# A change to a kernel

A Trainium2 kernel in Tile for eight cores. Each change is traced through the code before it is run; then its result is given, and at the end why.

## The inputs

From the reference program:

~~~python
kernel_name = 'mk_seq_postln_d1_jaxref_r8_e930ce'
~~~

The reference program's inputs, by name, type and shape, before any split over the cores:

~~~text
L0_attn_hidden_states: bfloat16 [32, 256, 128]
L0_attn_x_proj_mu: bfloat16 [128]
L0_attn_xl_w1: bfloat16 [32, 128]
L0_attn_xl_w2: bfloat16 [160, 32]
L0_attn_xl_b2: bfloat16 [160]
L0_attn_x_out_w: bfloat16 [128, 160]
L0_attn_x_bias: bfloat16 [5, 128]
L0_attn_r_w: bfloat16 [64, 128]
L0_attn_w_w1: bfloat16 [64, 128]
L0_attn_w_w2: bfloat16 [64, 64]
L0_attn_w_b: bfloat16 [64]
L0_attn_k_w: bfloat16 [64, 128]
L0_attn_v_w: bfloat16 [128, 128]
L0_attn_g_w: bfloat16 [128, 128]
L0_attn_bonus: bfloat16 [4, 16]
L0_attn_gn_weight: bfloat16 [128]
L0_attn_gn_bias: bfloat16 [128]
L0_attn_o_w: bfloat16 [128, 128]
L0_ffn_router_w: bfloat16 [128, 16]
L0_ffn_expert_bias: bfloat16 [16]
L0_ffn_shared_w1: bfloat16 [1, 128, 512]
L0_ffn_shared_b1: bfloat16 [1, 512]
L0_ffn_shared_w2: bfloat16 [1, 512, 128]
L0_ffn_shared_b2: bfloat16 [1, 128]
L0_ffn_routed_w1: bfloat16 [16, 128, 512]
L0_ffn_routed_b1: bfloat16 [16, 512]
L0_ffn_routed_w2: bfloat16 [16, 512, 128]
L0_ffn_routed_b2: bfloat16 [16, 128]
~~~

## The kernel

This version passes the check below. Parts that the changes do not touch are left out, as marked.

~~~python
import numpy as np
import concourse.bass as bass
from concourse import mybir
from concourse.libnrt import PhysicalAddress, get_dma_mask_from_physical, logical_to_physical_core_id
ACT = mybir.ActivationFunctionType
OP = mybir.AluOpType
F32 = mybir.dt.float32
BF = mybir.dt.bfloat16
I32 = mybir.dt.int32
AXL = mybir.AxisListType.X
NE = 16
D = 5
NS = NE + D
def input_shard_spec():
    return {"L0_attn_hidden_states": (("core_a", "core_b", "hbm"), None, None)}
def kernel(tc, ins, outs):
    nc = tc.nc
    A = {k.replace("L0_attn_", "a_").replace("L0_ffn_", "f_"): v for k, v in ins.items()}
    out = outs[0]
    V, S, T, P = nc.vector, nc.scalar, nc.tensor, nc.gpsimd
    from contextlib import ExitStack
    with ExitStack() as es:
        const = es.enter_context(tc.sbuf_pool(name="const", bufs=1))
        wk1 = es.enter_context(tc.sbuf_pool(name="wk1", bufs=1))
# ... lines 25 to 29 left out
        cur = [0]
        def bank(name):
            return psum.tile([128, 512], F32, name=name, tag=f"bank{cur[0]}")
        def bankb(name):
            return psum.tile([128, 1024], BF, name=name, tag=f"bank{cur[0]}")
# ... lines 35 to 64 left out
        xt = const.tile([128, 8, 128], BF, name="xt")
        ct = const.tile([128, cols], BF, name="ct")
        cid = const.tile([128, 128], BF, name="cid")
        wn_a = const.tile([128, 128], BF, name="wn_a")
        wn_l = const.tile([32, 128], BF, name="wn_l")
        wn_w = const.tile([64, 128], BF, name="wn_w")
        wn_c = const.tile([128, 160], BF, name="wn_c")
        wn_d = const.tile([128, 32], BF, name="wn_d")
        wn_e = const.tile([32, 32], BF, name="wn_e")
        w2n = const.tile([64, 64], BF, name="w2n")
        wn_v = const.tile([128, 128], BF, name="wn_v")
        wn_g = const.tile([128, 128], BF, name="wn_g")
        wn_o = const.tile([128, 128], BF, name="wn_o")
        vr = const.tile([8, 128], BF, name="vr")
        vs = const.tile([8, 128], BF, name="vs")
        vb1 = const.tile([68, 128], BF, name="vb1")
        rw = const.tile([128, NE], BF, name="rw")
        b2r = const.tile([NE + 1, 128], BF, name="b2r")
        w1 = const.tile([128, NE + 1, 512], BF, name="w1")
        w2 = const.tile([128, NE + 1, 4, 128], BF, name="w2")
        every = const.tile([128, 8, 1024], BF, name="every")
# ... lines 86 to 88 left out
        SP = nc.sync
        SP.dma_start(out=xt[:, 0:4, :], in_=xv[:, 0:4, :])
        S.dma_start(out=cid[:], in_=cdram[:, 0:128])
        SP.dma_start(out=wn_l[:], in_=A["a_xl_w1"][:, :])
        S.dma_start(out=vr[0:1, :], in_=A["a_x_proj_mu"][:].unsqueeze(0))
        P.dma_start(out=vr[1:6, :], in_=A["a_x_bias"][:, :])
        SP.dma_start(out=wn_d[:], in_=A["a_xl_w2"][0:128, :])
        S.dma_start(out=vr[6:7, :], in_=A["a_xl_b2"][0:128].unsqueeze(0))
        SP.dma_start(out=wn_e[:], in_=A["a_xl_w2"][128:160, :])
        S.dma_start(out=vr[7:8, 0:32], in_=A["a_xl_b2"][128:160].unsqueeze(0))
        SP.dma_start(out=xt[:, 4:8, :], in_=xv[:, 4:8, :])
        P.dma_start(out=vs[2:3, :], in_=A["a_gn_weight"][:].unsqueeze(0))
        P.dma_start(out=vs[3:4, :], in_=A["a_gn_bias"][:].unsqueeze(0))
        P.dma_start(out=vs[4:5, 0:NE], in_=A["f_expert_bias"][:].unsqueeze(0))
        SP.dma_start(out=wn_c[:], in_=A["a_x_out_w"][:, :])
        S.dma_start(out=vs[0:1, :].rearrange("p (b k) -> p b k", b=2), in_=A["a_w_b"][:].unsqueeze(0).unsqueeze(0).broadcast_to([1, 2, 64]))
        S.dma_start(out=vs[1:2, :].rearrange("p (b k) -> p b k", b=2), in_=A["a_bonus"].rearrange("h k -> (h k)").unsqueeze(0).unsqueeze(0).broadcast_to([1, 2, 64]))
# ... lines 106 to 113 left out
        SP.dma_start(out=rw[:], in_=A["f_router_w"][:, :])
        SP.dma_start(out=b2r[0:NE, :], in_=A["f_routed_b2"][:, :])
        SP.dma_start(out=b2r[NE : NE + 1, :], in_=A["f_shared_b2"][:, :])
        SP.dma_start(out=vb1[0:64, :], in_=A["f_routed_b1"].rearrange("e (k p) -> (e k) p", p=128))
        SP.dma_start(out=vb1[64:68, :], in_=A["f_shared_b1"].rearrange("e (k p) -> (e k) p", p=128))
# ... lines 119 to 127 left out
        iot = const.tile([128, 512], F16, name="iot")
        SP.dma_start(out=iot[:], in_=idram[:, :])
        ident = cid
        def ctv(k_):
            o_, n_ = off[k_]
            return ct[:, o_ : o_ + n_]
        hmb = ctv("hmb")
        mhalf = const.tile([128, 8], F32, name="mhalf")
        P.memset(mhalf[:], -0.5)
        zer = const.tile([128, 256], F32, name="zer")
        P.memset(zer[:], 0.0)
        warm = const.tile([128, 256], BF, name="warm")
# ... lines 140 to 144 left out
        def transposed(src, rows, cols_, name):
            ps = bankb("ps_" + name)
            T.transpose(out=ps[0:cols_, 0:rows], in_=src, identity=ident[0:rows, 0:rows])
            return ps
        xl1 = const.tile([128, 2, 32], BF, name="xl1")
        vec = const.tile([128, 8], F32, name="vec")
        ves = const.tile([128, 8], F32, name="ves")
        xl2 = const.tile([32, 160], BF, name="xl2")
        xo = const.tile([128, 128], BF, name="xo")
        xo4 = const.tile([32, 128], BF, name="xo4")
        wb = const.tile([128, 64], BF, name="wb")
        ww2 = const.tile([64, 64], BF, name="ww2")
        wrk = const.tile([128, 128], BF, name="wrk")
        hm = const.tile([128, 4], F32, name="hm")
        wv = const.tile([128, 128], BF, name="wv")
        wg = const.tile([128, 128], BF, name="wg")
        wo = const.tile([128, 128], BF, name="wo")
        gbc = const.tile([128, 256], BF, name="gbc")
        ebc = const.tile([128, NE], F32, name="ebc")
        iota16 = const.tile([128, NE], F32, name="iota16")
        vb = const.tile([128, 68], F32, name="vb")
        vb2 = const.tile([128, NE + 1, 8], F32, name="vb2")
        xna = const.tile([128, 8, 128], BF, name="xna")
        xTa = const.tile([128, 1024], BF, name="xTa")
        mifa = const.tile([128, 8, 2], F32, name="mifa")
        wtsa = const.tile([128, 8, 2], F32, name="wtsa")
        oh = const.tile([128, 8, 2, NE], BF, name="oh")
        mm = const.tile([128, 8, NE], BF, name="mm")
        cb = const.tile([128, 8, NE + 1], BF, name="cb")
        comb = const.tile([128, 8, NE + 1], F32, name="comb")
        cT = const.tile([NE + 1, 1024], BF, name="cT")
        b2s = const.tile([NE + 1, 128], BF, name="b2s")
        rk = const.tile([128, 8, 2], F32, name="rk")
        sls = const.tile([128, 8, 2], F32, name="sls")
        slo = const.tile([128, 8, 2], F32, name="slo")
        zb = const.tile([128, 256], BF, name="zb")
        P.memset(zb[:], 0.0)
        V.memset(cb[:, :, NE : NE + 1], 1.0)
        V.memset(comb[:, :, NE : NE + 1], 1.0)
        def prep_xl():
            ps = transposed(wn_l[:], 32, 128, "wl")
            S.copy(out=xl1[:, 0, :], in_=ps[:, 0:32])
            ps = transposed(vr[:], 8, 128, "vec")
            V.tensor_copy(vec[:], ps[:, 0:8])
            V.tensor_scalar(out=xl1[:, 1, :], in0=xl1[:, 0, :], scalar1=vec[:, 0:1], scalar2=None, op0=OP.mult)
        def prep_x0():
            ps = transposed(wn_d[:], 128, 32, "wd0")
            V.tensor_copy(xl2[:, 0:128], ps[0:32, 0:128])
            ps = transposed(wn_e[:], 32, 32, "wd1")
            V.tensor_copy(xl2[:, 128:160], ps[0:32, 0:32])
        def prep_mu():
            ps = transposed(wn_c[:, 0:128], 128, 128, "wc0")
            V.tensor_copy(xo[:], ps[:, 0:128])
            ps = transposed(wn_c[:, 128:160], 128, 32, "wc1")
            V.tensor_copy(xo4[:], ps[0:32, 0:128])
        def prep_w():
            ps = transposed(vs[:], 8, 128, "ves")
            S.copy(out=ves[:], in_=ps[:, 0:8])
            ps = transposed(wn_w[:], 64, 128, "wb")
            S.copy(out=wb[:], in_=ps[:, 0:64])
            ps = transposed(w2n[:], 64, 64, "w2n")
            S.copy(out=ww2[:], in_=ps[0:64, 0:64])
        def prep_rk():
            ps = transposed(wn_a[:], 128, 128, "wa")
            S.copy(out=wrk[:], in_=ps[:, 0:128])
            P.tensor_tensor(out=hm[:], in0=hmb[:, 0:4], in1=hmb[:, 4:8], op=OP.add)
        def prep_v():
            psf = bank("ps_v")
            T.matmul(psf[:, 0:128], lhsT=wn_v[:], rhs=ctv("cen"), start=True, stop=True)
            S.copy(out=wv[:], in_=psf[:, 0:128])
            ps = transposed(wn_g[:], 128, 128, "wg")
            S.copy(out=wg[:], in_=ps[:, 0:128])
        def prep_bc():
            psf = bank("ps_bc")
            selv = ctv("sel").rearrange("p (u c) -> p u c", u=3)
            for u in range(3):
                T.matmul(psf[:, 128 * u : 128 * u + 128], lhsT=selv[0:8, u, :], rhs=vs[:], start=True, stop=True)
            S.activation(out=gbc[:], in_=psf[:, 0:256], func=ACT.Copy, scale=0.5)
            S.copy(out=ebc[:], in_=psf[:, 256 : 256 + NE])
            P.tensor_copy(iota16[:], ctv("iota"))
        def prep_o():
            ps = transposed(wn_o[:], 128, 128, "wo")
            S.copy(out=wo[:], in_=ps[:, 0:128])
            ps = transposed(vb1[:], 68, 128, "vb1")
            S.copy(out=vb[:], in_=ps[:, 0:68])
        LV = (128, 64, 32, 16, 8, 4, 2, 1)
        hT = const.tile([128, 4, 257], BF, name="hT")
        V.memset(hT[:, :, 0:1], 0.0)
        osb = const.tile([128, 8, 128], BF, name="osb")
        Kz = [const.tile([128, 2, 2, 64], BF, name=f"Kz{g}") for g in range(2)]
        Rz = [const.tile([128, 4, 2, 2, 64], BF, name=f"Rz{g}") for g in range(2)]
# ... lines 236 to 239 left out
        Lp = [const.tile([128, 257], F32, name=f"Lp{g}") for g in range(2)]
        def attention(g):
            work = wkA[g]
            pst = bankb("ps_hT")
            for i in range(4):
                T.transpose(out=pst[:, 128 * i : 128 * i + 128], in_=xt[:, 4 * g + i, :], identity=ident[:])
            V.tensor_copy(hT[:, 2 * g : 2 * g + 2, 1:257], pst[:, 0:512].rearrange("p (b t) -> p b t", b=2))
            h = hT[:, 2 * g : 2 * g + 2, 1:257]
            hc = work.tile([128, 512], BF, name="hc")
            P.tensor_copy(hc[:].rearrange("p (b t) -> p b t", b=2), h)
            yield
            dl = work.tile([128, 2, 256], BF, name="dl")
# ... lines 252 to 255 left out
            ps = bank("ps_xl")
            T.matmul(ps[0:32, :], lhsT=xl1[:, 0, :], rhs=h, start=True, stop=False)
            T.matmul(ps[0:32, :], lhsT=xl1[:, 1, :], rhs=dl[:], start=False, stop=True)
            t1 = work.tile([32, 512], BF, name="t1", tag="t1")
            yield
            S.activation(out=t1[:], in_=ps[0:32, :], func=ACT.Tanh)
            yield
            if g == 0:
# ... lines 264 to 266 left out
            x1 = work.tile([128, 512], BF, name="x1", tag="x1")
            yield
            S.activation(out=x1[:], in_=ps[:], func=ACT.Tanh, bias=vec[:, 6:7])
            yield
            ps = bank("ps_x04")
            T.matmul(ps[0:32, :], lhsT=xl2[:, 128:160], rhs=t1[:], start=True, stop=True)
            x14 = work.tile([32, 512], BF, name="x14", tag="x14")
            S.activation(out=x14[:], in_=ps[0:32, :], func=ACT.Tanh, bias=vec[0:32, 7:8])
            yield
            if g == 0:
                prep_mu()
            dm = []
            for n in range(5):
# ... lines 280 to 285 left out
                d = work.tile([128, 2, 256], BF, name=f"dm{n}")
                df = d[:].rearrange("p b t -> p (b t)")
                if n >= 3:
                    mu_ = work.tile([128, 512], BF, name=f"mu{n}")
# ... lines 290 to 302 left out
            tw = work.tile([64, 2, 256], BF, name="tw", tag="tw")
# ... lines 304 to 309 left out
            ew = work.tile([128, 256], F32, name="ew")
            yield
            S.activation(out=ew[:], in_=ps[:, 0:256], func=ACT.Exp, bias=ves[:, 0:1])
            lw = work.tile([128, 256], F32, name="lw")
# ... lines 314 to 316 left out
            L = Lp[g]
# ... lines 318 to 331 left out
            kb = work.tile([128, 256], BF, name="kb")
            S.copy(out=kb[:], in_=psk[:, 0:256])
            rb = work.tile([128, 256], BF, name="rb")
            S.copy(out=rb[:], in_=psr[:, 0:256])
            yield
            r4 = work.tile([128, 4, 256], BF, name="r4")
            for hh in range(4):
                V.tensor_scalar(out=r4[:, hh, :], in0=rb[:], scalar1=hm[:, hh : hh + 1], scalar2=None, op0=OP.mult)
            rkb = work.tile([128, 256], BF, name="rkb")
# ... lines 341 to 350 left out
            vv = work.tile([128, 4, 4, 32], BF, name="vv")
# ... lines 352 to 359 left out
            tg = work.tile([128, 512], BF, name="tg")
            S.activation(out=tg[:], in_=ps[:], func=ACT.Tanh, scale=0.5)
            yield
            sg = work.tile([128, 4, 128], BF, name="sg")
# ... lines 364 to 366 left out
            sgw = work.tile([128, 4, 128], BF, name="sgw")
            P.tensor_tensor(out=sgw[:], in0=sg[:], in1=gbc[:, 0:128].unsqueeze(1).broadcast_to([128, 4, 128]), op=OP.mult)
            sgb = work.tile([128, 4, 128], BF, name="sgb")
# ... lines 370 to 375 left out
            cc = work.tile([128, 2, 8], F32, name="cc")
            V.tensor_copy(cc[:].rearrange("p a b -> p (a b)"), psc[:, 0:16])
            vc = work.tile([128, 4, 4, 32], BF, name="vc")
# ... lines 379 to 387 left out
            for grp_i, grp in enumerate(((128, 64, 32), (16, 8, 4, 2))):
                D = work.tile([128, len(grp), 2, 128], F32, name=f"D{grp_i}", tag=f"tD{grp_i}")
# ... lines 390 to 398 left out
                E = work.tile([128, len(grp), 2, 128], BF, name=f"E{grp_i}", tag=f"tE{grp_i}")
                S.activation(out=E[:].rearrange("p u k c -> p (u k c)"), in_=D[:].rearrange("p u k c -> p (u k c)"), func=ACT.Exp)
                yield
                for u, m in enumerate(grp):
# ... lines 403 to 407 left out
                    else:
                        Kc[m] = work.tile([128, 128], BF, name=f"Kc{m}")
                        Rc[m] = work.tile([128, 4, 128], BF, name=f"Rc{m}")
# ... lines 411 to 417 left out
            Aoff = work.tile([128, 2, 4, 128], BF, name="Aoff", tag="tE1")
            Adg = work.tile([128, 4, 4, 128], BF, name="Adg", tag="tD1")
            kodd = kb[:].rearrange("p (n h) -> p n h", h=2)
            rodd = r4[:].rearrange("p a (n h) -> p a n h", h=2)
            for b2 in range(2):
                R = slice(64 * b2, 64 * b2 + 64)
# ... lines 424 to 431 left out
                M2 = work.tile([128, 4, 128], BF, name=f"M2{b2}")
# ... lines 433 to 451 left out
                for d in range(2):
                    pv = psA[d][:].rearrange("p (a b) -> p a b", a=4)
                    for q in range(2):
                        Q = slice(64 * d + 32 * q, 64 * d + 32 * q + 32)
# ... lines 456 to 463 left out
            pso = bank("ps_o")
            T.matmul(pso[:], lhsT=ident[:], rhs=vc[:].rearrange("p a b c -> p (a b c)"), start=True, stop=False, skip_group_check=True)
            for b2 in range(2):
                for d in range(2):
                    i = 2 * b2 + d
                    for hh in range(4):
                        dst = pso[:, 128 * i + 32 * hh : 128 * i + 32 * hh + 32]
                        if d == 1:
                            T.matmul(dst, lhsT=Aoff[:, b2, hh, :], rhs=vv[:, 2 * b2, hh, :], start=False, stop=False, skip_group_check=True)
                        T.matmul(dst, lhsT=Adg[:, i, hh, :], rhs=vv[:, i, hh, :], start=False, stop=(i == 3 and hh == 3), skip_group_check=True)
            yield
            sq = work.tile([128, 16, 32], F32, name="sq", tag="tD0")
            S.activation(out=sq[:].rearrange("p a b -> p (a b)"), in_=pso[:], func=ACT.Square, scale=float(1.0 / np.sqrt(32.0)))
            yield
            var = work.tile([128, 16], F32, name="var")
            V.tensor_reduce(out=var[:], in_=sq[:], axis=AXL, op=OP.add)
            V.tensor_scalar(out=var[:], in0=var[:], scalar1=1e-5, scalar2=None, op0=OP.add)
            y = work.tile([128, 16], F32, name=f"nry{g}")
            yi = work.tile([128, 16], I32, name="nryi")
            V.tensor_scalar(out=yi[:], in0=var[:].bitcast(I32), scalar1=1, scalar2=None, op0=OP.logical_shift_right)
            V.tensor_scalar(out=y[:].bitcast(I32), in0=yi[:], scalar1=-1.0, scalar2=float(0x5F3759DF), op0=OP.mult, op1=OP.add)
            for it in range(2):
                yield
                ta = work.tile([128, 16], F32, name=f"nra{it}")
                V.scalar_tensor_tensor(out=ta[:], in0=y[:], scalar=-0.5, in1=y[:], op0=OP.mult, op1=OP.mult)
                yield
                tb2 = work.tile([128, 16], F32, name=f"nrb{it}")
                V.tensor_mul(tb2[:], ta[:], var[:])
                y2 = work.tile([128, 16], F32, name=f"nry_{it}")
                V.scalar_tensor_tensor(out=y2[:], in0=tb2[:], scalar=1.5, in1=y[:], op0=OP.add, op1=OP.mult)
                y = y2
            yield
            on = work.tile([128, 16, 32], BF, name="on", tag="t1")
            V.tensor_tensor(out=on[:], in0=pso[:].rearrange("p (a b) -> p a b", b=32), in1=y[:].unsqueeze(2).broadcast_to([128, 16, 32]), op=OP.mult)
            yield
            on2 = work.tile([128, 512], BF, name="on2", tag="x1")
            V.tensor_mul(on2[:], on[:].rearrange("p a b -> p (a b)"), sgw[:].rearrange("p a b -> p (a b)"))
            yield
            on3 = work.tile([128, 4, 128], BF, name="on3", tag="x14")
            V.tensor_add(on3[:].rearrange("p a b -> p (a b)"), on2[:], sgb[:].rearrange("p a b -> p (a b)"))
            yield
            pst = bankb("ps_oT")
            for i in range(4):
                T.transpose(out=pst[:, 128 * i : 128 * i + 128], in_=on3[:, i, :], identity=ident[:])
            yield
            oT = work.tile([128, 512], BF, name="oT", tag="tw")
            S.copy(out=oT[:], in_=pst[:, 0:512])
            yield
            psy = bank("ps_y")
            for i in range(4):
                T.matmul(psy[:, 128 * i : 128 * i + 128], lhsT=oT[:].rearrange("p (t i) -> p t i", i=4)[:, :, i], rhs=wo[:], start=True, stop=False)
                T.matmul(psy[:, 128 * i : 128 * i + 128], lhsT=hc[:].rearrange("p (t i) -> p t i", i=4)[:, :, i], rhs=ident[:], start=False, stop=True)
            yield
            xn = xna[:, 4 * g : 4 * g + 4, :]
            layernorm([psy[:, 128 * i : 128 * i + 128] for i in range(4)], [xna[:, 4 * g + i, :] for i in range(4)], work)
            yield
            pst = bankb("ps_xT")
            for i in range(4):
                T.transpose(out=pst[:, 128 * i : 128 * i + 128], in_=xn[:, i, :], identity=ident[:])
            yield
            V.tensor_copy(xTa[:, 512 * g : 512 * g + 512], pst[:, 0:512])
        def rsqrt(src, n, eps, pool, tag):
            t = [pool.tile([128, n], F32, name=f"nr{tag}_{q}") for q in range(9)]
            ti = pool.tile([128, n], I32, name=f"nri{tag}")
            V.tensor_scalar(out=t[0][:], in0=src, scalar1=eps, scalar2=None, op0=OP.add)
            V.tensor_scalar(out=ti[:], in0=t[0][:].bitcast(I32), scalar1=1, scalar2=None, op0=OP.logical_shift_right)
            V.tensor_scalar(out=t[1][:].bitcast(I32), in0=ti[:], scalar1=-1.0, scalar2=float(0x5F3759DF), op0=OP.mult, op1=OP.add)
            y = t[1]
            for it in range(2):
                a_, b_, c_ = t[2 + 3 * it : 5 + 3 * it]
                V.scalar_tensor_tensor(out=a_[:], in0=y[:], scalar=-0.5, in1=y[:], op0=OP.mult, op1=OP.mult)
                V.tensor_mul(b_[:], a_[:], t[0][:])
                V.scalar_tensor_tensor(out=c_[:], in0=b_[:], scalar=1.5, in1=y[:], op0=OP.add, op1=OP.mult)
                y = c_
            return y
        def layernorm(src, dst, pool):
            n = len(src)
            st = pool.tile([128, n, 6], F32, name="ln_st")
            mv = pool.tile([128, n, 2], F32, name="ln_mv")
# ... lines 543 to 546 left out
            rs = pool.tile([128, n], F32, name="ln_rs")
            t = pool.tile([128, n], F32, name="ln_t")
            V.tensor_scalar(out=t[:], in0=mv[:, :, 1], scalar1=1e-5, scalar2=None, op0=OP.add)
            P.tensor_tensor(out=rs[:], in0=t[:], in1=mhalf[:, 0:n], op=OP.pow)
            for i in range(n):
                V.tensor_scalar(out=dst[i], in0=src[i], scalar1=mv[:, i, 0:1], scalar2=rs[:, i : i + 1], op0=OP.subtract, op1=OP.mult)
        def prep_moe():
            V.tensor_copy(vb2[:, :, 0:4], vb[:].rearrange("p (e k) -> p e k", k=4))
            V.tensor_scalar(out=vb2[:, :, 4:8], in0=vb[:].rearrange("p (e k) -> p e k", k=4), scalar1=-1.0, scalar2=None, op0=OP.mult)
            z = big.tile([128, NE, 2, NE], BF, name="zb1")
            dg = ctv("dg").rearrange("p (a b) -> p a b", a=NE)
            for k in range(2):
                V.tensor_tensor(out=z[:, :, k, :], in0=dg, in1=vb2[:, 0:NE, 2 + k : 3 + k].broadcast_to([128, NE, NE]), op=OP.mult)
            ps = bank("ps_b2")
            for e in range(NE):
                for k in range(2):
                    T.matmul(ps[0:NE, 0:128], lhsT=z[:, e, k, :], rhs=w2[:, e, 2 + k, :], start=(e == 0 and k == 0), stop=(e == NE - 1 and k == 1))
            V.tensor_copy(b2s[:], b2r[:])
            V.tensor_tensor(out=b2s[0:NE, :], in0=ps[0:NE, 0:128], in1=b2r[0:NE, :], op=OP.add)
        def route(g):
            work = wkA[g]
            G = slice(4 * g, 4 * g + 4)
            ps = bank("ps_lg")
            for i in range(4):
                T.matmul(ps[:, NE * i : NE * i + NE], lhsT=xTa[:, 512 * g + 128 * i : 512 * g + 128 * i + 128], rhs=rw[:], start=True, stop=True)
            lg = work.tile([128, 4, NE], F32, name="lg")
            V.tensor_tensor(out=lg[:], in0=ps[:, 0 : 4 * NE].rearrange("p (a b) -> p a b", a=4), in1=ebc[:].unsqueeze(1).broadcast_to([128, 4, NE]), op=OP.add)
            mx = work.tile([128, 4, 8], F32, name="mx")
            mi = work.tile([128, 4, 8], mybir.dt.uint32, name="mi")
            for i in range(4):
                V.max(out=mx[:, i, :], in_=lg[:, i, :])
            for i in range(4):
                V.max_index(out=mi[:, i, :], in_max=mx[:, i, :], in_values=lg[:, i, :])
            mif = mifa[:, G, :]
            V.tensor_copy(mif, mi[:, :, 0:2])
            V.tensor_tensor(out=oh[:, G], in0=iota16[:].unsqueeze(1).unsqueeze(1).broadcast_to([128, 4, 2, NE]), in1=mif.unsqueeze(3).broadcast_to([128, 4, 2, NE]), op=OP.is_equal)
            V.tensor_tensor(out=mm[:, G, :], in0=oh[:, G, 0, :], in1=oh[:, G, 1, :], op=OP.add)
            psr_ = bank("ps_rk")
            T.matmul(psr_[:, 0 : 4 * NE], lhsT=ctv("ut"), rhs=mm[:, G, :].rearrange("p j e -> p (j e)"), start=True, stop=True)
            sq_ = work.tile([128, 4, 2, NE], F32, name="sq_")
            V.tensor_tensor(out=sq_[:], in0=oh[:, G], in1=psr_[:, 0 : 4 * NE].rearrange("p (j e) -> p j e", e=NE).unsqueeze(2).broadcast_to([128, 4, 2, NE]), op=OP.mult)
            V.tensor_reduce(out=rk[:, G, :], in_=sq_[:], axis=AXL, op=OP.add)
            s0 = work.tile([128, 4, 2], F32, name="s0")
            V.scalar_tensor_tensor(out=s0[:], in0=mif, scalar=32.0, in1=rk[:, G, :], op0=OP.mult, op1=OP.add)
            s1 = work.tile([128, 4, 2], F32, name="s1")
            V.tensor_scalar(out=s1[:], in0=rk[:, G, :], scalar1=31.5, scalar2=4096.0, op0=OP.is_gt, op1=OP.mult)
            V.tensor_add(sls[:, G, :], s0[:], s1[:])
            dif = work.tile([128, 4], F32, name="dif")
            P.tensor_tensor(out=dif[:], in0=mx[:, :, 1], in1=mx[:, :, 0], op=OP.subtract)
            ex = work.tile([128, 4], F32, name="ex")
            S.activation(out=ex[:], in_=dif[:], func=ACT.Exp)
            den = work.tile([128, 4], F32, name="den")
            V.tensor_scalar(out=den[:], in0=ex[:], scalar1=1.0, scalar2=None, op0=OP.add)
            V.reciprocal(out=wtsa[:, G, 0], in_=den[:])
            V.tensor_mul(wtsa[:, G, 1], ex[:], wtsa[:, G, 0])
            cm = work.tile([128, 4, 2, NE], F32, name="cm")
            P.tensor_tensor(out=cm[:], in0=oh[:, G], in1=wtsa[:, G, :].unsqueeze(3).broadcast_to([128, 4, 2, NE]), op=OP.mult)
            P.tensor_tensor(out=comb[:, G, 0:NE], in0=cm[:, :, 0, :], in1=cm[:, :, 1, :], op=OP.add)
            P.tensor_copy(cb[:, G, 0:NE], comb[:, G, 0:NE])
            pst = bankb("ps_cT")
            for i in range(4):
                T.transpose(out=pst[0 : NE + 1, 128 * i : 128 * i + 128], in_=cb[:, 4 * g + i, :], identity=ident[:])
            S.copy(out=cT[:, 512 * g : 512 * g + 512], in_=pst[0 : NE + 1, 0:512])
        for g in range(2):
            cur[0] = g
            for _ in attention(g):
                pass
            route(g)
        def n32(ap):
            return ap.rearrange("p (n s) -> p n s", s=32)
        def place(j, slots, c0, r0, nr, pm, E_=V):
            w_ = 32 * nr
            ta_ = work.tile([128, w_], BF, name=f"pwa{w_}")
            tb_ = work.tile([128, w_], BF, name=f"pwb{w_}")
            E_.tensor_scalar(out=ta_[:], in0=iot[:, c0 : c0 + w_], scalar1=slots[:, j, 0:1], scalar2=wtsa[:, j, 0:1], op0=OP.is_equal, op1=OP.mult)
            E_.tensor_scalar(out=tb_[:], in0=iot[:, c0 : c0 + w_], scalar1=slots[:, j, 1:2], scalar2=wtsa[:, j, 1:2], op0=OP.is_equal, op1=OP.mult)
            E_.tensor_tensor(out=Pw[:, r0 : r0 + nr, j, :], in0=n32(ta_[:]), in1=n32(tb_[:]), op=OP.add)
            pv = Pw[:, r0 : r0 + nr, j, :]
            if E_ is V:
                S.activation(out=n32(pm), in_=pv, func=ACT.Sign)
            else:
                E_.tensor_scalar(out=n32(pm), in0=pv, scalar1=0.0, scalar2=None, op0=OP.is_gt)
        def evac(k, out, in_):
            if k:
                V.tensor_copy(out, in_)
            else:
                S.copy(out=out, in_=in_)
        def dispatch(g, pm, r0, nr, eng):
            w_ = 32 * nr
            ps = bank("ps_xg")
            for jj in range(4):
                T.matmul(ps[:, w_ * jj : w_ * jj + w_], lhsT=xna[:, 4 * g + jj, :], rhs=pm[jj], start=True, stop=True, skip_group_check=True)
            evac(eng, xg[:, r0 : r0 + nr, 4 * g : 4 * g + 4, :], ps[:, 0 : 4 * w_].rearrange("p (j r s) -> p r j s", j=4, r=nr))
        def back(g, r0, nr, eng):
            ps = bankb("ps_pt")
            for r in range(nr):
                T.transpose(out=ps[:, 128 * r : 128 * r + 128], in_=Pw[:, r0 + r, 4 * g : 4 * g + 4, :].rearrange("p j s -> p (j s)"), identity=ident[:])
            evac(eng, pt[:, r0 : r0 + nr, g, :], ps[:, 0 : 128 * nr].rearrange("p (r t) -> p r t", t=128))
        def shared_h(g):
            for k in range(4):
                ps = bank("ps_hs")
                T.matmul(ps[:], lhsT=w1[:, NE, 128 * k : 128 * k + 128], rhs=xTa[:, 512 * g : 512 * g + 512], start=True, stop=True)
                S.activation(out=hs[:, g, k, :], in_=ps[:], func=ACT.Relu, bias=vb2[:, NE, k : k + 1])
        def prep(g, r0, nr, engs, be):
            if nr == NE:
                flat = [Rz[i][:].rearrange("p a b c d -> p (a b c d)") for i in range(2)]
                pm = [flat[jj // 2][:, 512 * (jj % 2) : 512 * (jj % 2) + 512] for jj in range(4)]
            else:
                pmt = work.tile([128, 4, 32 * nr], BF, name=f"pm{nr}")
                pm = [pmt[:, jj, :] for jj in range(4)]
            for jj in range(4):
                place(4 * g + jj, sls, 32 * r0, r0, nr, pm[jj])
            for q in range(nr // 4):
                dispatch(g, [v[:, 128 * q : 128 * q + 128] for v in pm], r0 + 4 * q, 4, engs[q])
            for q in range(0, nr, 8):
                back(g, r0 + q, min(8, nr - q), be)
        es0.close()
        big = es.enter_context(tc.sbuf_pool(name="big", bufs=1))
        work = es.enter_context(tc.sbuf_pool(name="workp", bufs=2))
        xg = big.tile([128, NS, 8, 32], BF, name="xg")
        pt = big.tile([128, NS, 2, 128], BF, name="pt")
        Pw = big.tile([128, NS, 8, 32], BF, name="Pw")
        hs = big.tile([128, 2, 4, 512], BF, name="hs")
        cur[0] = 0
        prep_moe()
        shared_h(0)
        prep(0, 0, 16, (0, 0, 0, 0), 0)
        AX = [bank(f"AX{q}") for q in range(4)]
        def accv(j):
            return AX[j % 4][:, 128 * (j // 4) : 128 * (j // 4) + 128]
        def acc_init(g):
            for i in range(4):
                j = 4 * g + i
                T.matmul(accv(j), lhsT=ident[:], rhs=xna[:, j, :], start=False, stop=False, skip_group_check=True)
                T.matmul(accv(j), lhsT=cT[:, 128 * j : 128 * j + 128], rhs=b2s[:], start=False, stop=False, skip_group_check=True)
                for k in range(4):
                    T.matmul(accv(j), lhsT=hs[:, g, k, 128 * i : 128 * i + 128], rhs=w2[:, NE, k, :], start=False, stop=False, skip_group_check=True)
        for q in range(4):
            T.matmul(AX[q][:, 0:256], lhsT=ident[:], rhs=zb[:], start=True, stop=False, skip_group_check=True)
        acc_init(0)
        cur[0] = 1
        shared_h(1)
        acc_init(1)
        prep(1, 0, 8, (0, 1), 0)
        nmx = wk1.tile([128, NE], F32, name="nmx")
        x1_ = wk1.tile([128, NE], F32, name="x1_")
        x2_ = wk1.tile([128, NE], F32, name="x2_")
        x3_ = wk1.tile([128, NE], F32, name="x3_")
        inc = wk1.tile([128, NE], F32, name="inc")
        ec = wk1.tile([1, D, NE], F32, name="ec")
        e2_ = wk1.tile([1, D, NE], F32, name="e2_")
        eid = wk1.tile([1, D + 1], F32, name="eid")
        eii = wk1.tile([1, D + 1], I32, name="eii")
        w1o = [wk1.tile([128, 512], BF, name=f"w1o{d}") for d in range(D)]
        w2o = [wk1.tile([128, 4, 128], BF, name=f"w2o{d}") for d in range(D)]
        vbo = [wk1.tile([128, 8], F32, name=f"vbo{d}") for d in range(D)]
        def overflow_ids():
            ps = bank("ps_ct")
            T.matmul(ps[:, 0:128], lhsT=ctv("ones"), rhs=mm[:].rearrange("p j e -> p (j e)"), start=True, stop=True)
            V.tensor_reduce(out=nmx[:], in_=ps[:, 0:128].rearrange("p (j e) -> p e j", e=NE), axis=AXL, op=OP.max)
            V.tensor_scalar(out=x1_[:], in0=nmx[:], scalar1=32.5, scalar2=None, op0=OP.is_gt)
            V.scalar_tensor_tensor(out=x2_[:], in0=nmx[:], scalar=64.5, in1=x1_[:], op0=OP.is_gt, op1=OP.add)
            V.scalar_tensor_tensor(out=x3_[:], in0=nmx[:], scalar=96.5, in1=x2_[:], op0=OP.is_gt, op1=OP.add)
            V.tensor_tensor_scan(out=inc[:], data0=x3_[:], data1=zer[:, 0:NE], initial=0.0, op0=OP.add, op1=OP.add)
            P.tensor_tensor(out=ec[:], in0=inc[0:1, :].unsqueeze(1).broadcast_to([1, D, NE]), in1=iota16[0:1, 0:D].unsqueeze(2).broadcast_to([1, D, NE]), op=OP.subtract)
            V.tensor_scalar(out=e2_[:], in0=ec[:], scalar1=0.5, scalar2=None, op0=OP.is_lt)
            V.tensor_reduce(out=eid[:, 0:D], in_=e2_[:], axis=AXL, op=OP.add)
            V.tensor_copy(eid[:, D : D + 1], inc[0:1, NE - 1 : NE])
            V.tensor_scalar(out=eii[:, 0:D], in0=eid[:, 0:D], scalar1=15.0, scalar2=None, op0=OP.min)
            V.tensor_copy(eii[:, D : D + 1], eid[:, D : D + 1])
            for d in range(D):
                ev = nc.sync.value_load(eii[0:1, d : d + 1], min_val=0, max_val=15)
                SP.dma_start(out=w1o[d][:], in_=A["f_routed_w1"][bass.ds(ev, 1)].rearrange("e c f -> c (e f)"))
                SP.dma_start(out=w2o[d][:], in_=A["f_routed_w2"][bass.ds(ev, 1)].rearrange("e (k p) c -> p (e k) c", p=128))
                SP.dma_start(out=vbo[d][:], in_=vb2[:, bass.ds(ev, 1), :].rearrange("p e k -> p (e k)"))
        def overflow():
            ob = wk1.tile([128, NE], F32, name="ob")
            V.tensor_sub(ob[:], inc[:], x3_[:])
            obb = wk1.tile([128, NE], F32, name="obb")
            V.tensor_scalar(out=obb[:], in0=ob[:], scalar1=32.0, scalar2=-32.0, op0=OP.mult, op1=OP.add)
            sq_ = wk1.tile([128, 8, 2, NE], F32, name="osq")
            P.tensor_tensor(out=sq_[:], in0=oh[:], in1=obb[:].unsqueeze(1).unsqueeze(1).broadcast_to([128, 8, 2, NE]), op=OP.mult)
            red = wk1.tile([128, 8, 2], F32, name="red")
            V.tensor_reduce(out=red[:], in_=sq_[:], axis=AXL, op=OP.add)
            o1 = wk1.tile([128, 8, 2], F32, name="o1")
            V.tensor_scalar(out=o1[:], in0=rk[:], scalar1=31.5, scalar2=4096.0, op0=OP.is_lt, op1=OP.mult)
            o2 = wk1.tile([128, 8, 2], F32, name="o2")
            V.tensor_add(o2[:], red[:], rk[:])
            V.tensor_add(slo[:], o1[:], o2[:])
            pmo = wk1.tile([128, 8, 32 * D], BF, name="pmo")
            for j in range(8):
                place(j, slo, 0, NE, D, pmo[:, j, :])
            for g in range(2):
                for q in range(0, D, 4):
                    n = min(4, D - q)
                    dispatch(g, [pmo[:, 4 * g + jj, 32 * q : 32 * q + 32 * n] for jj in range(4)], NE + q, n, g)
                back(g, NE, D, g)
        yb = [const.tile([128, 2, 128], BF, name=f"yb{r}") for r in range(3)]
        hhs = [big.tile([128, 4, 256], BF, name=f"hh{r}") for r in range(3)]
        def weights(rho):
            if rho < NE:
                return w1[:, rho, :], w2[:, rho], vb2[:, rho, :]
            return w1o[rho - NE][:], w2o[rho - NE][:], vbo[rho - NE][:]
        def r_h(rho):
            w1v, _, bv = weights(rho)
            hh = hhs[rho % 3]
            xr = xg[:, rho].rearrange("p j s -> p (j s)")
            for kk in range(2):
                ps = bank("ps_h")
                for k in range(2):
                    kq = 2 * kk + k
                    T.matmul(ps[:, 256 * k : 256 * k + 256], lhsT=w1v[:, 128 * kq : 128 * kq + 128], rhs=xr, start=True, stop=True, skip_group_check=True)
                if kk == 0:
                    for k in range(2):
                        S.activation(out=hh[:, k, :], in_=ps[:, 256 * k : 256 * k + 256], func=ACT.Relu, bias=bv[:, k : k + 1])
                else:
                    V.tensor_tensor(out=hh[:, 2:4, :], in0=ps[:].rearrange("p (k n) -> p k n", k=2), in1=bv[:, 6:8].unsqueeze(2).broadcast_to([128, 2, 256]), op=OP.max)
        def r_y(rho):
            _, w2v, _ = weights(rho)
            hh = hhs[rho % 3]
            psy = bank("ps_y")
            for hf in range(2):
                for k in range(4):
                    T.matmul(psy[:, 128 * hf : 128 * hf + 128], lhsT=hh[:, k, 128 * hf : 128 * hf + 128], rhs=w2v[:, k, :], start=(k == 0), stop=(k == 3), skip_group_check=True)
            S.copy(out=yb[rho % 3][:].rearrange("p a b -> p (a b)"), in_=psy[:, 0:256])
        def r_c(rho):
            for hf in range(2):
                for jj in range(4):
                    R = slice(32 * jj, 32 * jj + 32)
                    T.matmul(accv(4 * hf + jj), lhsT=pt[R, rho, hf, :], rhs=yb[rho % 3][R, hf, :], start=False, stop=(rho == NS - 1), skip_group_check=True)
        r_h(0)
        for rho in range(NS):
            if rho == 1:
                prep(1, 8, 8, (1, 1), 1)
            if rho == 3:
                overflow_ids()
            if rho == 5:
                overflow()
            if rho + 1 < NS:
                r_h(rho + 1)
            r_y(rho)
            if rho:
                r_c(rho - 1)
        r_c(NS - 1)
        tot = nc.values_load(eii[0:1, D : D + 1], min_val=0, max_val=64)
        flat = Pw[:].rearrange("p n j s -> p (n j s)")
        facc = [flat[:, 1024 * i : 1024 * i + 1024].bitcast(F32) for i in range(3)]
        with tc.If(tot > D):
            for g in range(2):
                acc = facc[0]
                ps = bank("ps_f")
                for i in range(4):
                    sj = slice(512 * g + 128 * i, 512 * g + 128 * i + 128)
                    T.matmul(ps[:, 128 * i : 128 * i + 128], lhsT=cT[:, sj], rhs=b2r[:], start=True, stop=False)
                    T.matmul(ps[:, 128 * i : 128 * i + 128], lhsT=xTa[:, sj], rhs=ident[:], start=False, stop=True)
                V.tensor_copy(acc, ps[:])
                for e in range(NE + 1):
                    hv = hs[:, e % 2]
                    for k in range(4):
                        ps = bank("ps_f")
                        T.matmul(ps[:], lhsT=w1[:, e, 128 * k : 128 * k + 128], rhs=xTa[:, 512 * g : 512 * g + 512], start=True, stop=True)
                        S.activation(out=hv[:, k, :], in_=ps[:], func=ACT.Relu, bias=vb2[:, e, k : k + 1])
                    ps = bank("ps_f")
                    for i in range(4):
# ... lines 811 to 813 left out
                    for i in range(4):
                        sl_ = slice(128 * i, 128 * i + 128)
                        V.scalar_tensor_tensor(out=acc2[:, sl_], in0=ps[:, sl_], scalar=comb[:, 4 * g + i, e : e + 1], in1=acc[:, sl_], op0=OP.mult, op1=OP.add)
                    acc = acc2
                for i in range(4):
                    V.tensor_copy(accv(4 * g + i), acc[:, 128 * i : 128 * i + 128])
        for g in range(2):
            st = wk1.tile([128, 4, 6], F32, name=f"fst{g}")
            mv = wk1.tile([128, 4, 2], F32, name=f"fmv{g}")
            for i in range(4):
                V.bn_stats(out=st[:, i, :], in_=accv(4 * g + i))
            for i in range(4):
                V.bn_aggr(out=mv[:, i, :], in_=st[:, i, :])
            rs = rsqrt(mv[:, :, 1], 4, 1e-5, wk1, f"f{g}")
            nb = wk1.tile([128, 4], F32, name=f"fnb{g}")
            V.scalar_tensor_tensor(out=nb[:], in0=mv[:, :, 0], scalar=-1.0, in1=rs[:], op0=OP.mult, op1=OP.mult)
            for i in range(4):
                j = 4 * g + i
                if i < 2:
                    V.tensor_scalar(out=osb[:, j, :], in0=accv(j), scalar1=mv[:, i, 0:1], scalar2=rs[:, i : i + 1], op0=OP.subtract, op1=OP.mult)
                else:
                    S.activation(out=osb[:, j, :], in_=accv(j), func=ACT.Identity, bias=nb[:, i : i + 1], scale=rs[:, i : i + 1])
        with tc.collective(replica_groups=[list(range(8))], shared_outs=[every[:]], sems=2) as cc_:
            for arm in tc.SwitchCoreId([mybir.EngineType.Pool], n=256):
# ... lines 838 to 855 left out
        for g in range(2):
            for q in range(2):
                (nc.sync if q == 0 else nc.scalar).dma_start(out=ov[:, 4 * q : 4 * q + 4, g, :], in_=every[:, 4 * q : 4 * q + 4, 512 * g : 512 * g + 512])
~~~

## The check

Each version is built for the chip and then run in the instruction-level simulator with its race detector on. The run must end, and the outputs must be finite and agree with the reference within bounds. A version can fail by a data race, a semaphore race, a deadlock, NaN or inf, wrong values, a read of memory that it has not written, or a refusal by the build. The simulator fills memory that was never written with NaN and refuses most reads of bytes that still belong to an earlier tile. Tile gives a tile its slot at its first write; tiles of one tag take their slots in the order in which the code first writes them, while other ready work may be reordered; a deadlock over slots is found when the kernel is built.

## Change 1, to the kernel above

~~~diff
--- before.py
+++ after.py
@@ -642,24 +642,23 @@
             for r in range(nr):
                 T.transpose(out=ps[:, 128 * r : 128 * r + 128], in_=Pw[:, r0 + r, 4 * g : 4 * g + 4, :].rearrange("p j s -> p (j s)"), identity=ident[:])
             evac(eng, pt[:, r0 : r0 + nr, g, :], ps[:, 0 : 128 * nr].rearrange("p (r t) -> p r t", t=128))
-        def shared_h(g):
-            for k in range(4):
+        def shared_h(g, ks=range(4), E_=S):
+            for k in ks:
                 ps = bank("ps_hs")
                 T.matmul(ps[:], lhsT=w1[:, NE, 128 * k : 128 * k + 128], rhs=xTa[:, 512 * g : 512 * g + 512], start=True, stop=True)
-                S.activation(out=hs[:, g, k, :], in_=ps[:], func=ACT.Relu, bias=vb2[:, NE, k : k + 1])
-        def prep(g, r0, nr, engs, be):
+                if E_ is S:
+                    S.activation(out=hs[:, g, k, :], in_=ps[:], func=ACT.Relu, bias=vb2[:, NE, k : k + 1])
+                else:
+                    V.tensor_scalar(out=hs[:, g, k, :], in0=ps[:], scalar1=vb2[:, NE, k : k + 1], scalar2=0.0, op0=OP.add, op1=OP.max)
+        def pmbuf(nr):
             if nr == NE:
                 flat = [Rz[i][:].rearrange("p a b c d -> p (a b c d)") for i in range(2)]
-                pm = [flat[jj // 2][:, 512 * (jj % 2) : 512 * (jj % 2) + 512] for jj in range(4)]
-            else:
-                pmt = work.tile([128, 4, 32 * nr], BF, name=f"pm{nr}")
-                pm = [pmt[:, jj, :] for jj in range(4)]
-            for jj in range(4):
-                place(4 * g + jj, sls, 32 * r0, r0, nr, pm[jj])
+                return [flat[jj // 2][:, 512 * (jj % 2) : 512 * (jj % 2) + 512] for jj in range(4)]
+            pmt = work.tile([128, 4, 32 * nr], BF, name=f"pm{nr}")
+            return [pmt[:, jj, :] for jj in range(4)]
+        def gather(g, pm, r0, nr, engs):
             for q in range(nr // 4):
                 dispatch(g, [v[:, 128 * q : 128 * q + 128] for v in pm], r0 + 4 * q, 4, engs[q])
-            for q in range(0, nr, 8):
-                back(g, r0 + q, min(8, nr - q), be)
         es0.close()
         big = es.enter_context(tc.sbuf_pool(name="big", bufs=1))
         work = es.enter_context(tc.sbuf_pool(name="workp", bufs=2))
@@ -670,12 +669,21 @@
         cur[0] = 0
         prep_moe()
         shared_h(0)
-        prep(0, 0, 16, (0, 0, 0, 0), 0)
+        pm = pmbuf(NE)
+        for jj in range(4):
+            place(jj, sls, 0, 0, NE, pm[jj])
+        gather(0, pm, 0, NE, (0, 0, 0, 0))
+        cur[0] = 1
+        pm = pmbuf(8)
+        for jj in range(4):
+            place(4 + jj, sls, 0, 0, 8, pm[jj])
+        gather(1, pm, 0, 8, (0, 1))
+        cur[0] = 0
         AX = [bank(f"AX{q}") for q in range(4)]
         def accv(j):
             return AX[j % 4][:, 128 * (j // 4) : 128 * (j // 4) + 128]
-        def acc_init(g):
-            for i in range(4):
+        def acc_init(g, tiles=range(4)):
+            for i in tiles:
                 j = 4 * g + i
                 T.matmul(accv(j), lhsT=ident[:], rhs=xna[:, j, :], start=False, stop=False, skip_group_check=True)
                 T.matmul(accv(j), lhsT=cT[:, 128 * j : 128 * j + 128], rhs=b2s[:], start=False, stop=False, skip_group_check=True)
@@ -685,9 +693,6 @@
             T.matmul(AX[q][:, 0:256], lhsT=ident[:], rhs=zb[:], start=True, stop=False, skip_group_check=True)
         acc_init(0)
         cur[0] = 1
-        shared_h(1)
-        acc_init(1)
-        prep(1, 0, 8, (0, 1), 0)
         nmx = wk1.tile([128, NE], F32, name="nmx")
         x1_ = wk1.tile([128, NE], F32, name="x1_")
         x2_ = wk1.tile([128, NE], F32, name="x2_")
@@ -733,14 +738,12 @@
             o2 = wk1.tile([128, 8, 2], F32, name="o2")
             V.tensor_add(o2[:], red[:], rk[:])
             V.tensor_add(slo[:], o1[:], o2[:])
-            pmo = wk1.tile([128, 8, 32 * D], BF, name="pmo")
-            for j in range(8):
-                place(j, slo, 0, NE, D, pmo[:, j, :])
-            for g in range(2):
-                for q in range(0, D, 4):
-                    n = min(4, D - q)
-                    dispatch(g, [pmo[:, 4 * g + jj, 32 * q : 32 * q + 32 * n] for jj in range(4)], NE + q, n, g)
-                back(g, NE, D, g)
+        pmo = wk1.tile([128, 8, 32 * D], BF, name="pmo")
+        def overflow_gather(g):
+            for q in range(0, D, 4):
+                n = min(4, D - q)
+                dispatch(g, [pmo[:, 4 * g + jj, 32 * q : 32 * q + 32 * n] for jj in range(4)], NE + q, n, g)
+            back(g, NE, D, g)
         yb = [const.tile([128, 2, 128], BF, name=f"yb{r}") for r in range(3)]
         hhs = [big.tile([128, 4, 256], BF, name=f"hh{r}") for r in range(3)]
         def weights(rho):
@@ -774,17 +777,35 @@
                 for jj in range(4):
                     R = slice(32 * jj, 32 * jj + 32)
                     T.matmul(accv(4 * hf + jj), lhsT=pt[R, rho, hf, :], rhs=yb[rho % 3][R, hf, :], start=False, stop=(rho == NS - 1), skip_group_check=True)
+        def filler(rho):
+            if rho == 0:
+                back(0, 0, 8, 0)
+                back(1, 0, 8, 1)
+            elif rho == 1:
+                pm = pmbuf(8)
+                for jj in range(4):
+                    place(4 + jj, sls, 256, 8, 8, pm[jj])
+                gather(1, pm, 8, 8, (1, 1))
+                overflow_ids()
+                overflow()
+                for j in range(8):
+                    place(j, slo, 0, NE, D, pmo[:, j, :], P)
+            elif rho == 3:
+                back(0, 8, 8, 1)
+            elif rho == 4:
+                back(1, 8, 8, 1)
+            elif rho in (5, 6, 7, 8):
+                shared_h(1, [rho - 5], V if rho % 2 else S)
+            elif rho in (9, 10, 11, 12):
+                acc_init(1, [rho - 9])
+            elif rho in (13, 14):
+                overflow_gather(rho - 13)
         r_h(0)
         for rho in range(NS):
-            if rho == 1:
-                prep(1, 8, 8, (1, 1), 1)
-            if rho == 3:
-                overflow_ids()
-            if rho == 5:
-                overflow()
             if rho + 1 < NS:
                 r_h(rho + 1)
             r_y(rho)
+            filler(rho)
             if rho:
                 r_c(rho - 1)
         r_c(NS - 1)
~~~

### Trace

1. Hunks in order.
 (a) `shared_h(g, ks, E_)`: the loop covers `ks`; a VectorE form of the Relu is added. Touches `hs`, `vb2` and tag `bank{cur}`.
 (b) `prep` is split into `pmbuf(nr)` (`Rz` views or tile `pm8`), `gather` (the `dispatch` calls) and bare `place` and `back` calls.
 (c) Before the loop: place and gather for group 0 (16 experts) under `cur[0] = 0`, for group 1 (8 experts) under `cur[0] = 1`, then `cur[0] = 0` for `AX`.
 (d) `acc_init(g, tiles)` takes a subset; the calls `shared_h(1)`, `acc_init(1)`, `prep(1, 0, 8, ...)` go away there.
 (e) `pmo` moves out of `overflow`; `overflow_gather(g)` takes its dispatch and back.
 (f) `filler(rho)` runs after `r_y(rho)` and before `r_c(rho - 1)`, and spreads the removed work over trips 0 to 14. Overflow placement passes `P` as `E_`.

2. Names. Is every name bound before a call? `filler` binds its own `pm` and `j` and uses them only inside the branch `rho == 1`. `pmo`, `back`, `gather`, `overflow_ids`, `overflow` and `slo` exist before `r_h(0)`. The default `E_=S` resolves from `V, S, T, P = ...`. The outer `pm` is rebound after the first gather has been emitted, and `gather` receives it as an argument. All names resolve.

3. PSUM tags. Can the `AX` tiles or later tiles starve? Group 0 uses `bank0`. Group 1's early gather makes two `ps_xg` tiles of tag `bank1`, each written by four matmuls and drained by `evac`, on S then V. With `cur[0] = 0` restored, four `AX` tiles take tag `bank0`, after all earlier `bank0` tiles have had their readers. Thereafter `cur[0] = 1`, so loop temporaries never ask for the tag held by `AX`. The pool line is left out, so its slot count is not read; the `AX` demand on `bank0` is four tiles as before. Each loop temporary on `bank1` is written and immediately read by one evacuation path: `r_h` makes two tiles in succession, `r_y` one, `back` one, and so on. None waits for a later tile's writer. No cycle follows.

4. `xg`, bytes before first read. `r_h(0)` reads `xg[:, 0]`, token tiles 0..7. `gather(0, pm, 0, NE, ...)` writes rows 0..15, tiles 0..3, in four dispatches of four rows. `gather(1, pm, 0, 8, (0, 1))` writes rows 0..7, tiles 4..7. So `r_h(0)` to `r_h(7)` are covered. `r_h(8)` is emitted at trip 7; `gather(1, pm, 8, 8, (1, 1))` came at trip 1. `r_h(16)` is emitted at trip 15; `overflow_gather(0)` and `(1)` came at 13 and 14 and write rows 16..19, then row 20 (n = 4, then n = 1). Row 20 is the last, read at trip 19. All rows precede their reads.

5. `pt`. The first `r_c` is `r_c(0)`, at trip 1, reading `pt[R, 0, hf, :]` for both halves. `filler(0)` has `back(0, 0, 8, 0)` and `back(1, 0, 8, 1)`, so rows 0..7 are written for both. Middle: `r_c(8)` runs at trip 9; `back(0, 8, 8, 1)` at 3 and `back(1, 8, 8, 1)` at 4 cover rows 8..15. Last: `r_c(16)` at trip 17 and `r_c(20)` after the loop use rows 16..20 from trips 13 and 14. `ps_pt` holds 8*128 = 1024 bf16, exactly the `bankb` width. Closed.

6. `Pw`. Are the transposes reading placed columns? `back(0, ...)` reads tiles 0..3 of rows 0..15, from `place(jj, sls, 0, 0, NE, ...)`. `back(1, 0, 8)` reads rows 0..7 of tiles 4..7 from the early placement. Rows 8..15 of those tiles come from trip 1, `place(4 + jj, sls, 256, 8, 8, ...)`; 32*8 = 256 matches the old `32 * r0`. Rows 16..20 come from the P placement. The fallback reuses `Pw` as `facc` only after the loop, where Tile orders it behind these reads.

7. P placement. Is each operand legal? `iot`, `slots`, `wtsa`, `ta_`, `tb_`, `Pw` and `pmo` are all SBUF tiles, so the rule of the Trainium skill's PSUM page that GpSimd cannot reach PSUM is met. Shapes: w_ = 160, `iot[:, 0:160]`, two `[128,1]` F32 scalars, output `n32` = `[128,5,32]`. The `else` arm of `place` computes `is_gt` 0.0; Sign of a nonnegative weight gives the same 0 or 1. The operations `is_equal`, `mult`, `is_gt` on GpSimd are ordinary elementwise forms; the Trainium skill does not say otherwise nor list them one by one, so a small build risk remains. Successive Pool instructions keep the same partitions, and Tile generates the waits, so the cross-core stale read cannot arise.

8. Slots in `workp` (bufs=2). `pm8` is requested twice in all; two slots suffice. `pwa160`/`pwb160` rotate eight times, each pair freed by the add on P. `pwa256` rotates on V over two calls of four. No tile waits on a later one. Sizes equal the old ones: `pmo` is still `[128, 8, 160]` BF in `wk1`, so space does not grow.

9. Overflow values. `overflow_ids()` before `overflow()` still supplies `inc` and `x3_`; `mm`, `oh` and `rk` are complete from `route(0)` and `route(1)`. `slo` is written by `V.tensor_add(slo[:], ...)` before the P placements read it. The three weight DMAs per d go out on SP earlier than before and are read first by `r_h(16)`; Tile tracks these tiles. `vb2` was written in `prep_moe`. Ordered.

10. Delayed `acc_init(1)`. Does a late residual overwrite partial sums? `AX[q][:, 0:256]` is opened by one matmul with `start=True` and `zb`; every later matmul into it has `start=False`. At trip 9, `acc_init(1, [0])` adds to `AX[0][:, 128:256]`, already holding `r_c(0..7)`. By the PSUM page the bits are set for those columns, so it adds; addition commutes. It reads all four k of `hs[:, 1, ...]`, written at trips 5..8. The last tile is at trip 12, and only `r_c(20)` carries `stop=True`. All of group 1 is added exactly once, tiles 0..3.

11. VectorE Relu. For rho = 5 and 7 (k = 0 and 2) V computes max(ps + bias, 0.0), one PSUM input, bf16 output to SBUF, `[128,1]` F32 scalar. Trips 6 and 8 use S with the same bias. This equals Relu with full bias, consistent with `b2s` correcting only rows 0..NE-1. Values unchanged.

12. Engine sharing of banks. `AX` is touched only by TensorE until `bn_stats` or the fallback; the loop's other banks hand over one writer to one reader under Tile's tracking. The fallback rewrites `hs` and `accv` after the loop, past every `acc_init`.

13. Weighing. No step found an unwritten read, a slot cycle or a changed value. The riskiest new access is the late `acc_init(1)` into live accumulators, closed by `start=False` after the one `zb` matmul; next is placement on P, whose operands are all in SBUF. The forecast is a pass.

Verdict before the run: it passes the check (chance of passing: 85 in 100).

### Result

The version failed with a data race.

~~~text
concourse.bass_interp.WorkerRaceCondition: Worker process crashed during simulation: 1 (exit code 1), 2 (exit code 1), 3 (exit code 1), 4 (exit code 1), 5 (exit code 1), 6 (exit code 1), 7 (exit code 1), 8 (exit code 1)
Worker 1 raised bass_rust.PsumBankConflict: PSUM bank conflict (core 0): PE WRITE(AX1_1293) and the earlier PE WRITE(AX1_1293) both use PSUM bank 1, partitions 0-31, and nothing orders them: the earlier instruction is PE instruction #1500 and engine PE is only synchronized with PE instructions through #1460. PSUM collision: two Tensor Engine matmuls from different row tiles (stationary operands at SBUF partitions 32 and 0, tiling mode 32x128) write the same PSUM bank quadrant (partitions 0-127 and 0-127) without ordering. The PE array runs different row tiles of one tiling mode concurrently; o [cut]
Prior Instruction I-1852 :  PE Matmult out=[dt.float32@AX1_1293_set+128:[[512, 128], [1, 128]]] in=[dt.bfloat16@yb2_1351_set+8320:[[256, 32], [1, 128]], dt.bfloat16@pt_1152_set+174208:[[5376, 32], [1, 128]]] start_tensor_calc=False stop_tensor_calc=False tile_size=(32, 128) tile_position=(32, 0) ldweights=False  layer=timed_kernel
Current Instruction I-1875 :  PE Matmult out=[dt.float32@AX1_1293_set+128:[[512, 128], [1, 128]]] in=[dt.bfloat16@b2s_233_set:[[128, 17], [1, 128]], dt.bfloat16@cT_232_set+640:[[1024, 17], [1, 128]]] start_tensor_calc=False stop_tensor_calc=False tile_size=(32, 128) tile_position=(0, 0) ldweights=False  layer=timed_kernel
Prior Instruction Traceback:
File "kernel.py", line 810, in kernel
r_c(rho - 1)
File "kernel.py", line 779, in r_c
T.matmul(accv(4 * hf + jj), lhsT=pt[R, rho, hf, :], rhs=yb[rho % 3][R, hf, :], start=False, stop=(rho == NS - 1), skip_group_check=True)
~~~

## Trying a fix

The message, cut after "concurrently; o", names two TensorE writes into AX1 at offset 128, the columns of accv(5). The prior one is r_c(8) in trip 9: yb2 is yb[8 % 3], its operands start at partition 32. The current one multiplies cT (640 = 128 * 5) by b2s: 17 rows, row tile (0, 0). It belongs to acc_init(1, [1]), which filler(10) now issues. PE is synchronized only through #1460, short of #1500. The elif for rho 9 to 12 set this off. r_c(9), right behind it, has the same conflict in reverse, and AX2 and AX3 have both. The repair must keep 17-row writes before all of r_c, where the evacuation of psy orders them. Issuing only these eight early keeps the spread of the 128-row work; with the 17-row writes left late, extra synchronization would be needed on both sides.

~~~diff
--- before.py
+++ after.py
@@ -687,9 +687,10 @@
                 j = 4 * g + i
                 T.matmul(accv(j), lhsT=ident[:], rhs=xna[:, j, :], start=False, stop=False, skip_group_check=True)
-                T.matmul(accv(j), lhsT=cT[:, 128 * j : 128 * j + 128], rhs=b2s[:], start=False, stop=False, skip_group_check=True)
                 for k in range(4):
                     T.matmul(accv(j), lhsT=hs[:, g, k, 128 * i : 128 * i + 128], rhs=w2[:, NE, k, :], start=False, stop=False, skip_group_check=True)
         for q in range(4):
             T.matmul(AX[q][:, 0:256], lhsT=ident[:], rhs=zb[:], start=True, stop=False, skip_group_check=True)
+        for j in range(8):
+            T.matmul(accv(j), lhsT=cT[:, 128 * j : 128 * j + 128], rhs=b2s[:], start=False, stop=False, skip_group_check=True)
         acc_init(0)
         cur[0] = 1
~~~

Each of the eight bias products is still added once, after the zb matmul opens its bank. r_c(0) needs yb[0], copied from a psy that TensorE writes after them, so that wait orders the row tiles. Late additions then contract 128 rows; the identity matmul for accv(5) drew no report before the failing one. No tile or byte is added. The remaining risk is a mixed-mode report or a fault in trips 11 to 20, which seems modest. Chance of passing: 85 in 100.

The patched version passed the check.

The run confirms that nothing reported remains once the eight `cT` matmuls precede every `r_c`; the patched version was not run on a chip. This cures the fault: `r_c(0)` waits for a copy made after them. "The repair must keep 17-row writes before all of r_c" is too strong: in `AX[0]` both sides use row tile 0. Given up is the spreading of group 1's four bias matmuls over trips 9 to 12. For this cure only the three for `AX[1]` to `AX[3]` had to move; the one for `AX[0]` goes along.

## Why change 1 failed

The rule comes from the message and the Trainium skill's PSUM page: TensorE writes from different row tiles of one tiling mode must not meet unordered in one bank and quadrant.

In the kernel before the change, as written, both `acc_init` calls precede every `r_c`, and `r_c(0)` waits for `S.copy` into `yb`, itself after later PE work.

On a chip, the PSUM page gives error 1004 when such writes overlap. Full-array matmuls stand between in the written order; the issued order is unprinted, so harm is unclear (not run).

The trace in hindsight. Step 10 was too narrow. It asked only whether the late `acc_init(1)` adds correctly, and closed on `start=False` and commutativity. Step 12 then said "`AX` is touched only by TensorE" as if that made it safe; it did not ask what orders two TensorE writes. The PSUM page's row-tile rule was never applied.

The printed shapes showed it: `cT = const.tile([NE + 1, 1024], ...)` is a 17-row stationary operand at partition 0, while `pt[R, rho, hf, :]` starts at 32 for jj = 1. Trip 9, whose tile is j = 4, is harmless in this respect, since `AX[0]` uses row tile 0 both times; trip 10 is the first mismatch. Step 13 named the right access as riskiest but closed it with the wrong line. The patched version keeps the late full-array additions that step 10 judged and moves only the 17-row ones.

To carry over. When matmuls into a shared accumulator bank are moved among row-tiled ones, compare each stationary operand's start partition and row count per bank and quadrant; different row tiles of one mode that write the same bank and quadrant need ordering beyond the TensorE queue.
